# A change to a kernel

A Trainium2 kernel in raw Bass. Each change is traced through the code before it is run; then its result is given, and at the end why.

## The inputs

From the reference program:

~~~python
kernel_name = 'mk_lm_tower_d4_tok_ids768_r4_a88902'
~~~

The reference program's inputs, by name, type and shape:

~~~text
x: int32 [16, 128]
L0_tok_token_emb_table: float32 [119547, 192]
L0_tok_token_type_emb_table: float32 [2, 192]
L0_tok_full_position_emb_table: float32 [128, 192]
L0_attn_Wq: float32 [192, 192]
L0_attn_bq: float32 [192]
L0_attn_Wk: float32 [192, 192]
L0_attn_bk: float32 [192]
L0_attn_Wv: float32 [192, 192]
L0_attn_bv: float32 [192]
L0_ffn_router_w: float32 [16, 192]
L0_ffn_w1: float32 [192, 3072]
L0_ffn_w2: float32 [3072, 192]
L1_attn_norm_w: float32 [192]
L1_attn_norm_b: float32 [192]
L1_attn_in_w: float32 [768, 192]
L1_attn_conv_w: float32 [384, 4]
L1_attn_conv_b: float32 [384]
L1_attn_xproj_w: float32 [44, 384]
L1_attn_dt_w: float32 [384, 12]
L1_attn_dt_b: float32 [384]
L1_attn_A_log: float32 [384, 16]
L1_attn_D: float32 [384]
L1_attn_out_w: float32 [192, 384]
L1_ffn_Wr: float32 [8, 192]
L1_ffn_W1: float32 [8, 768, 192]
L1_ffn_b1: float32 [8, 768]
L1_ffn_W2: float32 [8, 192, 768]
L1_ffn_b2: float32 [8, 192]
L1_ffn_sW1: float32 [768, 192]
L1_ffn_sb1: float32 [768]
L1_ffn_sW2: float32 [192, 768]
L1_ffn_sb2: float32 [192]
L2_attn_w_qkv: float32 [576, 192]
L2_attn_b_qkv: float32 [576]
L2_attn_w_proj: float32 [192, 192]
L2_attn_b_proj: float32 [192]
L2_ffn_P: float32 [8, 192, 16]
L2_ffn_C: float32 [8, 64, 16]
L2_ffn_W1: float32 [8, 64, 16, 32]
L2_ffn_b1: float32 [8, 64, 32]
L2_ffn_W2: float32 [8, 64, 32, 16]
L2_ffn_b2: float32 [8, 64, 16]
L2_ffn_G1: float32 [128, 64]
L2_ffn_g1b: float32 [64]
L2_ffn_G2: float32 [64, 192]
L2_ffn_g2b: float32 [192]
L3_attn_w_qkv: float32 [192, 2304]
L3_attn_scale: float32 [12]
L3_attn_w_out: float32 [768, 192]
L3_attn_b_out: float32 [192]
L3_ffn_switch_w: float32 [192, 8]
L3_ffn_switch_b: float32 [8]
L3_ffn_w1: float32 [8, 192, 768]
L3_ffn_b1: float32 [8, 768]
L3_ffn_w2: float32 [8, 768, 192]
L3_ffn_b2: float32 [8, 192]
~~~

## The kernel

This version passes the check below. Parts that the changes do not touch are left out, as marked.

~~~python
from contextlib import ExitStack
import concourse.bass as bass
from concourse import mybir
F32 = mybir.dt.float32
BF16 = mybir.dt.bfloat16
I32 = mybir.dt.int32
I16 = mybir.dt.int16
BF16_ONE = 0x3F80
ALU = mybir.AluOpType
ACT = mybir.ActivationFunctionType
AX = mybir.AxisListType
P = 128
NB = 16
D = 192
DC = 96
NG = 4
GS = NB // NG
GT = GS * P
T = NB * P
# ... lines 20 to 25 left out
        self.eng, self.sem, self.base, self.n = eng, sem, 0, 0
    def round(self, i, per_round, before=0):
# ... lines 28 to 30 left out
    def end_round(self, before=0):
# ... lines 32 to 35 left out
    def step(self, ins):
        self.n += 1
        ins.then_inc(self.sem, 1)
        self.eng.wait_ge(self.sem, self.base + self.n)
# ... lines 40 to 50 left out
    def sb(self, name, shape, dt=F32):
        return self.ctx.enter_context(self.nc.sbuf_tensor(f"{self.name}_{name}", shape, dt))
    def psum(self, name, shape, dt=F32):
        return self.ctx.enter_context(self.nc.psum_tensor(f"{self.name}_{name}", shape, dt))
    def sem(self, name):
        self.sems.append(self.nc.alloc_semaphore(f"{self.name}_{name}"))
        return self.sems[-1]
# ... lines 58 to 61 left out
def embed_stage(nc, m, a):
    with Stage(nc, "emb") as s:
# ... lines 64 to 71 left out
        ids_in, consts_in, rows_in = s.sem("ids_in"), s.sem("consts_in"), s.sem("rows_in")
# ... lines 73 to 84 left out
        def _(pool):
            pool.wait_ge(ids_in, 16)
            for b in range(NB):
                nc.gpsimd.indirect_dma_start(
                    m.h[:, b, :], None, a["table"],
                    bass.IndirectOffsetOnAxis(ap=ids[:, b:b + 1], axis=0)).then_inc(rows_in, 16)
# ... lines 91 to 96 left out
        def _(v):
# ... lines 98 to 104 left out
            v.wait_ge(rows_in, 16 * NB)
# ... lines 106 to 130 left out
def norm_stage(nc, m, a, name, src=None, router=None, n_routes=0, affine=None, want_xn=False, add_src=False):
    src = m.h if src is None else src
    with Stage(nc, name) as s:
        sq = s.sb("sq", [P, NB, D])
        tot, runs = s.sb("tot", [P, NB]), s.sb("runs", [P, NB, D // 16])
# ... lines 136 to 139 left out
        rows = [s.sb(f"rows{i}", [P, GS, D]) for i in range(2)]
        cols = [s.sb(f"cols{i}", [DC, 2, GT]) for i in range(2)]
        turned = [s.psum(f"turned{i}", [P, 2, 512]) for i in range(2)]
# ... lines 143 to 228 left out
        def _(act):
            act.wait_ge(var_ready, 1)
            nc.scalar.activation(std[:], var[:], ACT.Sqrt).then_inc(std_ready, 1)
            with act.Fori(0, NG // 2) as i:
                for k in range(2):
# ... lines 234 to 237 left out
                    nc.scalar.activation(cols[k][:], turned[k][0:DC], ACT.Copy).then_inc(cols_ready[k], 1)
# ... lines 239 to 247 left out
        def _(pool):
            with pool.Fori(0, NG // 2) as i:
                for k in range(2):
                    g = 2 * i + k
                    if want_xn:
                        pool.wait_ge(rows_ready[k], i + 1)
                        nc.gpsimd.tensor_copy(m.xn[:, bass.ds(g * GS, GS), :], rows[k][:]).then_inc(rows_kept[k], 1)
                    pool.wait_ge(cols_ready[k], i + 1)
                    nc.gpsimd.tensor_copy(m.xt[:, :, bass.ds(g * GT, GT)], cols[k][:]).then_inc(cols_kept[k], 1)
# ... lines 257 to 312 left out
def experts_stage(nc, m, a, name, tiles, func, w1, w2):
    E, NT = len(tiles), sum(tiles)
    NUP = 3
    assert NT % NUP == 0
    with Stage(nc, name) as s:
# ... lines 318 to 329 stand in the diff
        @block.sync
# ... lines 331 to 344 stand in the diff
        @block.tensor
        def _(pe):
            pe.wait_ge(w_in, 32)
            with pe.Fori(0, NG) as g:
                pe.wait_ge(xg_ready, g + 1)
                def up_products(e):
                    for f in range(sum(tiles[:e]), sum(tiles[:e + 1])):
                        pe.wait_ge(h_ready, g * NT + f + 1)
# ... lines 353 to 355 left out
                        last.then_inc(up_ready, 1)
                def down_products(e):
                    f0 = sum(tiles[:e])
                    pe.wait_ge(h_ready, NUP + g * NT + f0 + tiles[e])
# ... lines 360 to 364 left out
                    last.then_inc(dn_ready, 1)
# ... lines 366 to 371 left out
        def _(act):
            act.wait_ge(w_in, 32)
            act.sem_inc(h_ready, NUP)
            with act.Fori(0, NG) as g:
                for e in range(E):
                    act.wait_ge(dn_ready, g * E + max(e - 1, 0))
                    for f in range(tiles[e]):
                        k = sum(tiles[:e]) + f
                        act.wait_ge(up_ready, g * NT + k + 1)
                        nc.scalar.activation(ht[e % 2][:, f, :], up[k % NUP][:], func).then_inc(h_ready, 1)
        @block.vector
        def _(v):
            with v.Fori(0, NG) as g:
                for e in range(E):
                    v.wait_ge(dn_ready, g * E + e + 1)
                    v.wait_ge(dn_added, g * E + e)
                    for t in range(GS):
                        at = m.h[:, bass.ds(g * GS + t, 1), :].rearrange("p a d -> p (a d)")
                        gate = m.gate[:, bass.ds(g * GS + t, 1), e:e + 1].rearrange("p a d -> p (a d)")
                        last = nc.vector.scalar_tensor_tensor(at, dn[e % 2][:, t, 0:D], gate, at, ALU.mult, ALU.add)
                    last.then_inc(dn_added, 1)
E3, F3 = 8, 6
# ... lines 394 to 401 stand in the diff
        w2 = s.sb("w2", [P, E3, W2_COLS])
        sw1 = s.sb("sw1", [DC, 2, F3, P])
        sw2 = s.sb("sw2", [P, F3, D])
        sb1 = s.sb("sb1", [P, F3])
        sb2 = s.sb("sb2", [1, D])
        shared = s.sb("shared", [P, 2, 2, F3, P])
        w1c = [shared[0:KX, i] for i in range(2)]
        w2c = [s.sb(f"w2c{i}", [P, F3 + 1, D]) for i in range(2)]
# ... lines 410 to 415 stand in the diff
        picked_bf = s.sb("picked_bf", [P, E3, NB], BF16)
        upto = s.sb("upto", [P, E3, NB])
        ahead = s.sb("ahead", [P, E3, NB], BF16)
# ... lines 419 to 422 left out
        place = [s.sb(f"place{k}", [P, NB]) for k in range(2)]
        place_i = [s.sb(f"place_i{k}", [P, NB], I32) for k in range(2)]
        share = [s.sb(f"share{k}", [P, NB]) for k in range(2)]
# ... lines 426 to 432 stand in the diff
               s.sb("sht", [P, F3, GT])]
        o = [s.sb(f"o{i}", [P, D]) for i in range(ORING)]
        up = [s.psum(f"up{i}", [P, 512]) for i in range(4)]
# ... lines 436 to 481 stand in the diff
            pool.wait_ge(s_dn, GS)
            for i in range(NT3):
                e = pool.value_load(expert_i[0:1, i:i + 1], min_val=0, max_val=E3 - 1)
                if i >= 1:
                    pool.wait_ge(w2_ready, i)
                if i >= 2:
                    pool.wait_ge(up_ready, 2 * (i - 1))
                nc.gpsimd.tensor_copy(w1c[i % 2].rearrange("k c f p -> k (c f p)"),
                                      w1[:, bass.ds(e, 1), :].rearrange("k a c -> k (a c)")).then_inc(w1_ready, 1)
                pool.wait_ge(w1_ready, i + 1)
# ... lines 492 to 507 stand in the diff
                for f in range(F3):
                    j = g * F3 + f
                    if j >= 4:
                        pe.wait_ge(s_h, j - 3)
# ... lines 512 to 514 left out
                    last.then_inc(s_up, 1)
            def shared_down(g):
                pe.wait_ge(s_h, F3 * (g + 1))
                for t in range(GS):
                    j = g * GS + t
                    if j >= 2:
                        pe.wait_ge(s_added, j - 1)
# ... lines 522 to 525 left out
                    last.then_inc(s_dn, 1)
            def turn(i):
                pe.wait_ge(rows_in[i % XRING], 16 * (i // XRING + 1))
# ... lines 529 to 532 left out
                last.then_inc(turned, 1)
            def up_products(i):
                pe.wait_ge(kept_x, i + 1)
                pe.wait_ge(w1_ready, i + 1)
                if i >= 2:
                    pe.wait_ge(h_ready, 2 * (i - 1))
                for f in range(F3):
# ... lines 540 to 543 left out
                    if f in (3, F3 - 1):
                        last.then_inc(up_ready, 1)
            def down_products(i):
                pe.wait_ge(h_ready, 2 * (i + 1))
                pe.wait_ge(w2_ready, i + 1)
                if i >= 2:
                    pe.wait_ge(o_ready, i - 1)
# ... lines 551 to 553 left out
                last.then_inc(dn_ready, 1)
            pe.wait_ge(split, 1)
# ... lines 556 to 565 left out
            pe.wait_ge(s_added, GS * EARLY)
# ... lines 567 to 574 left out
            pe.wait_ge(h_ready, 2 * NT3)
            pe.wait_ge(o_ready, NT3)
# ... lines 577 to 582 left out
        def _(act):
            def keep_shared(g):
                if g >= 2:
                    act.wait_ge(s_dn, GS * (g - 1))
                for f in range(F3):
                    j = g * F3 + f
                    act.wait_ge(s_up, j + 1)
                    nc.scalar.activation(sht[g % 2][:, f, :], up[j % 4][:], ACT.Relu, bias=sb1[:, f:f + 1])\
                        .then_inc(s_h, 1)
# ... lines 592 to 594 left out
            for i in range(NT3):
                if i >= 2:
                    act.wait_ge(dn_ready, i - 1)
                for half, (f0, f1) in enumerate(((0, 4), (4, F3))):
                    act.wait_ge(up_ready, 2 * i + half + 1)
                    nc.scalar.activation(ht[i % 2][:, f0:f1, :].rearrange("p f t -> p (f t)"),
                                         up[i % 2 * 2 + half][:, 0:(f1 - f0) * P], ACT.Relu).then_inc(h_ready, 1)
            for g in range(EARLY, NG):
                keep_shared(g)
        @block.vector
        def _(v):
            c = Chain(v, dve)
            chosen, gate = m.chosen[:], m.gate[:, :, 0:E3]
# ... lines 608 to 617 stand in the diff
            v.sem_inc(split, 1)
            v.wait_ge(counted, 1)
            c.step(nc.vector.tensor_tensor(upto[:], along(marks[:], 1, by_expert),
# ... lines 621 to 627 left out
            for k in range(2):
                c.step(nc.vector.scalar_tensor_tensor(mine[:], chosen, float(k), slot[:].rearrange("p e t -> p t e"),
                                                      ALU.is_equal, ALU.mult))
                c.step(nc.vector.tensor_reduce(place[k][:], mine[:], AX.X, ALU.add))
                c.step(nc.vector.tensor_copy(place_i[k][:], place[k][:]))
                v.sem_inc(placed, 1)
            ids = [1, NT3, E3]
            c.step(nc.vector.tensor_tensor(past[:], along(tiles[:], 2, ids), along(ends[0:1, :], 1, ids), ALU.is_ge))
            c.step(nc.vector.tensor_reduce(expert[:], past[:], AX.X, ALU.add))
            c.step(nc.vector.tensor_scalar(expert_i[:], expert[:], float(E3 - 1), None, ALU.min))
            v.sem_inc(tiles_known, 1)
# ... lines 639 to 644 stand in the diff
                    v.wait_ge(s_dn, j + 1)
                    nc.vector.scalar_tensor_tensor(m.h[:, j, :], dn[j % 2][:, 0:D], 0.2, m.h[:, j, :],
                                                   ALU.mult, ALU.add).then_inc(s_added, 1)
            def keep_x(i):
                v.wait_ge(turned, i + 1)
                if i >= 2:
                    v.wait_ge(up_ready, 2 * (i - 1))
                nc.vector.tensor_copy(xs[i % 2][0:DC], tr[:, 0:2 * P].rearrange("k (c t) -> k c t", c=2))\
                    .then_inc(kept_x, 1)
            def keep_o(i):
                v.wait_ge(dn_ready, i + 1)
                if i >= ORING:
                    v.wait_ge(stored[i % ORING], 16 * (i // ORING))
                nc.vector.tensor_tensor(o[i % ORING][:], dn[i % 2][:, 0:D], w2c[i % 2][:, F3, :], ALU.add)\
                    .then_inc(o_ready, 1)
            v.wait_ge(cleared, 2)
            for g in range(EARLY):
                add_shared(g)
            keep_x(0)
            for i in range(NT3):
                if i + 1 < NT3:
                    keep_x(i + 1)
                if i:
                    keep_o(i - 1)
            keep_o(NT3 - 1)
# ... lines 670 to 678 stand in the diff
def retention_stage(nc, m, a, scratch):
    with Stage(nc, "ret") as s:
        wq = s.sb("wq", [DC, 2, HG * P])
        wk = s.sb("wk", [DC, 2, HG * P])
# ... lines 683 to 698 left out
        back = s.sb("back", [P, NB, D])
# ... lines 700 to 704 left out
        o_ready, rs_ready, mean_ready = s.sem("o_ready"), s.sem("rs_ready"), s.sem("mean_ready")
        rsq_ready, var_ready, eps_added = s.sem("rsq_ready"), s.sem("var_ready"), s.sem("eps_added")
        std_ready, normed, stored = s.sem("std_ready"), s.sem("normed"), s.sem("stored")
# ... lines 708 to 710 left out
        def _(sp):
# ... lines 712 to 714 left out
            with sp.Fori(0, NB) as b:
                sp.wait_ge(normed, b + 1)
                sp.dma_start(scratch[bass.ds(b, 1)].rearrange("b h s d -> s (b h) d"), o[:]).then_inc(stored, 16)
            sp.wait_ge(stored, 16 * NB)
# ... lines 719 to 721 left out
        def _(pool):
            with pool.Fori(0, NB) as b:
                pool.wait_ge(proj_ready, b)
                nc.gpsimd.tensor_copy(xs[:], m.xt[:, :, bass.ds(b * P, P)]).then_inc(xs_ready, 1)
        @block.tensor
        def _(pe):
# ... lines 728 to 749 left out
            def outputs(b, par):
# ... lines 751 to 757 left out
                last.then_inc(o_ready, 1)
# ... lines 759 to 782 left out
        def _(v):
# ... lines 784 to 791 left out
            def sequence(b, par, more=True):
# ... lines 793 to 802 left out
                v.wait_ge(o_ready, b + 1)
                v.wait_ge(stored, 16 * b)
# ... lines 805 to 825 left out
            v.wait_ge(back_in, 16)
            nc.vector.tensor_tensor(m.h[:], m.h[:], back[:], ALU.add)
CAP = int(1.25 * T / 8)
SLOT_P, SLOT_T = 108, 3
# ... lines 830 to 838 stand in the diff
        w2 = s.sb("w2", [P, E7 * F7, D])
        b1 = s.sb("b1", [P, E7 * F7])
        b2 = s.sb("b2", [P, E7, D])
        base = s.sb("base", [P, E7])
# ... lines 843 to 845 left out
        p_row = s.sb("p_row", [P, T])
        route = s.sb("route", [P, NB, E7], BF16)
        above = [s.sb(f"above{i}", [P, T], BF16) for i in range(N_ABOVE)]
        level = [s.sb(f"level{i}", [P, P], BF16) for i in range(2)]
        count = s.sb("count", [P, NB, E7])
# ... lines 851 to 855 left out
        slot_in, slot_out = s.sb("slot_in", [P, NB], I32), s.sb("slot_out", [P, NB], I32)
        zero = s.sb("zero", [SLOT_P, NB * E7])
        rows = [s.sb(f"rows{i}", [SLOT_P, SLOT_T, D]) for i in range(3)]
        xs = [s.sb(f"xs{i}", [DC, 2, SLOTS]) for i in range(2)]
        ht = [s.sb(f"ht{i}", [P, F7, SLOTS]) for i in range(2)]
        o = [s.sb(f"o{i}", [SLOT_P, SLOT_T, D]) for i in range(2)]
        y = s.sb("y", [P, NB, D])
        up = [s.psum(f"up{i}", [P, 512]) for i in range(2)]
# ... lines 864 to 870 stand in the diff
             "turned copied key_out key_in consts_in zeroed w_in compared counted placed scattered "
             "turned_x kept_x up_ready h_ready dn_ready o_ready dve").split())
        rows_in = [s.sem(f"rows_in{i}") for i in range(3)]
        stored = [s.sem(f"stored{i}") for i in range(2)]
# ... lines 875 to 877 left out
        def _(sp):
# ... lines 879 to 889 left out
            sp.dma_start(w2[:], a["L3_w2"]).then_inc(w_in, 16)
            sp.wait_ge(scattered, 16 * NB)
            for e in range(E7 + 2):
                if e < E7:
                    if e >= 3:
                        sp.wait_ge(turned_x, e - 2)
                    sp.dma_start(rows[e % 3][:].rearrange("p t d -> p (t d)"), x_rows[e]).then_inc(rows_in[e % 3], 16)
                if e >= 2:
                    sp.wait_ge(o_ready, e - 1)
                    sp.dma_start(o_rows[e - 2], o[e % 2][:].rearrange("p t d -> p (t d)"))\
                        .then_inc(stored[e % 2], 16)
        @block.gpsimd
        def _(pool):
# ... lines 903 to 909 stand in the diff
                pool.wait_ge(stored[i], 16 * E7 // 2)
            for b in range(NB):
                nc.gpsimd.indirect_dma_start(y[:, b, :], None, m.out_scratch,
                                             bass.IndirectOffsetOnAxis(ap=slot_out[:, b:b + 1], axis=0))\
                    .then_inc(y_in[b], 16)
        @block.tensor
        def _(pe):
            nc.tensor.transpose(col_ps[0:NB, 0:P], m.prob_max[:], m.ident[:]).then_inc(turned, 1)
            pe.wait_ge(zeroed, 1)
            nc.tensor.matmul(cnt_ps[:, 0:NB * E7], m.ones[0:SLOT_P, :], zero[:], start=True, stop=False)
            for j in range(NB):
                pe.wait_ge(compared, j + 1)
                for t in range(NB):
                    last = nc.tensor.matmul(cnt_ps[:, t * E7:(t + 1) * E7], above[j % N_ABOVE][:, t * P:(t + 1) * P],
# ... lines 924 to 926 left out
            def turn(e):
                pe.wait_ge(rows_in[e % 3], 16 * (e // 3 + 1))
# ... lines 929 to 935 left out
            def up_products(e):
                pe.wait_ge(kept_x, e + 1)
                for f in range(F7):
                    k = e * F7 + f
                    if k >= 2:
                        pe.wait_ge(h_ready, k - 1)
# ... lines 942 to 944 left out
                    last.then_inc(up_ready, 1)
            def down_products(e):
                pe.wait_ge(h_ready, F7 * (e + 1))
                if e >= 2:
                    pe.wait_ge(o_ready, e - 1)
# ... lines 950 to 954 left out
                last.then_inc(dn_ready, 1)
# ... lines 956 to 966 left out
        def _(act):
            act.wait_ge(turned, 1)
            nc.scalar.activation(p_col[:], col_ps[0:NB, 0:P], ACT.Copy).then_inc(copied, 1)
            act.wait_ge(w_in, 64)
            for e in range(E7):
                if e >= 2:
                    act.wait_ge(dn_ready, e - 1)
                for f in range(F7):
                    k = e * F7 + f
                    act.wait_ge(up_ready, k + 1)
                    nc.scalar.activation(ht[e % 2][:, f, :], up[k % 2][:, 0:SLOTS], ACT.Gelu, bias=b1[:, k:k + 1])\
                        .then_inc(h_ready, 1)
        @block.vector
        def _(v):
# ... lines 981 to 1009 left out
            nc.vector.tensor_copy(slot_in[:], rank[:]).then_inc(placed, 1)
# ... lines 1011 to 1016 left out
            def keep_x(e):
                v.wait_ge(turned_x, e + 1)
                if e >= 2:
                    v.wait_ge(up_ready, F7 * (e - 1))
                nc.vector.tensor_copy(xs[e % 2][:], tr[:, :, 0:SLOTS]).then_inc(kept_x, 1)
            def keep_o(e):
                v.wait_ge(dn_ready, e + 1)
                if e >= 2:
                    v.wait_ge(stored[e % 2], 16 * (e // 2))
                nc.vector.tensor_tensor(o[e % 2][:], dn[e % 2][0:SLOT_P, 0:SLOT_T, 0:D],
                                        along(b2[0:SLOT_P, e, :], 1, [SLOT_P, SLOT_T, D]), ALU.add).then_inc(o_ready, 1)
# ... lines 1028 to 1039 left out
SS, SR, SM, SH, SG = 8, 16, 64, 32, 64
SK = 4
ET = P // SH
HT = SM // ET
# ... lines 1044 to 1055 left out
        self.eng, self.sem, self.n = eng, sem, 0
# ... lines 1057 to 1062 left out
    def step(self, ins):
        self.need(self.mark(ins))
# ... lines 1065 to 1080 left out
def codes_stage(nc, m, a):
    with Stage(nc, "cod") as s:
# ... lines 1083 to 1088 left out
        w2 = s.sb("w2", [P, SS * HT, SR])
# ... lines 1090 to 1098 left out
        wp = s.sb("wp", [P, GS * SS * NBLK, 32], BF16)
        total = s.sb("total", [P, GS * SS])
        z_part = [s.sb(f"z_part{i}", [P, 2, GT], BF16) for i in range(NPART)]
# ... lines 1102 to 1108 stand in the diff
        b2 = comb_t[:].rearrange("p h t -> p (h t)")[:, 0:2 * SS * 32].rearrange("p (n r) -> p n r", r=32)
        w1 = wt[1][:].rearrange("p n t -> p (n t)").bitcast(F32).rearrange("p (h f) -> p h f", h=2)
        w1_part = [hp[i][:].rearrange("p j t -> p (j t)").bitcast(BF16).rearrange("p (h f) -> p h f", h=2)
# ... lines 1112 to 1117 left out
        names = ("w_in p_in w1_in w1_split first_ready first_kept zeroed misc_ready misc_kept z_high z_low z_rest_ready z_mid "
                 "shifted exped weighted w_high w_rest w_mid w_low up_ready gate_ready h_ready gated downed "
                 "comb_kept b2_ready dve act_own").split()
        (w_in, p_in, w1_in, w1_split, first_ready, first_kept, zeroed, misc_ready, misc_kept, z_high, z_low, z_rest_ready, z_mid,
# ... lines 1122 to 1141 left out
        def _(pool):
            nc.gpsimd.memset(wp[:], 0.0).then_inc(zeroed, 1)
            pool.wait_ge(zeroed, 1)
            nc.gpsimd.memset(last_h[SG:SG + 1, :], 1.0).then_inc(zeroed, 1)
        @block.tensor
        def _(pe):
# ... lines 1148 to 1170 left out
            def turn_w(g, i, bank, ready):
# ... lines 1172 to 1175 left out
                turned = bank[:].bitcast(BF16)
# ... lines 1177 to 1200 left out
            def unit(g, k, j):
                u = g * UNITS + k * QS + j
                sub, f = QS * (k // HT) + j, code_of(k, j)
                if u >= BANKS:
                    pe.wait_ge(h_ready, u - BANKS + 1)
                nc.tensor.matmul(up[u % BANKS][:], w1r[:, sub, f * P:(f + 1) * P], zr[g % 2][:, sub, :],
                                 start=True, stop=True).then_inc(up_ready, 1)
# ... lines 1208 to 1278 left out
        def _(act):
# ... lines 1280 to 1313 left out
            def unit(g, k, j):
                u, step = g * UNITS + k * QS + j, g * STEPS + k
                sub, f = QS * (k // HT) + j, code_of(k, j)
                act.wait_ge(up_ready, u + 1)
                if step >= HOLD:
                    act.wait_ge(downed, step - HOLD + 1)
                nc.scalar.activation(hp[step % HOLD][:, j, :], up[u % BANKS][:], ACT.Gelu_apprx_tanh,
                                     bias=b1[:, sub * HT + f:sub * HT + f + 1]).then_inc(h_ready, 1)
# ... lines 1322 to 1329 left out
            for i in range(N_W):
# ... lines 1331 to 1338 left out
                if i == 3 * N_W // 4:
                    act.wait_ge(zeroed, 2)
# ... lines 1341 to 1383 left out
        def _(v):
            own = Own(v, dve)
            full = [P, SS, SM]
            maxed, cleared, found, chosen, inverted = ([0] * GS for _ in range(5))
# ... lines 1388 to 1433 left out
            def unit(g, k, j):
                u, step = g * UNITS + k * QS + j, g * STEPS + k
                v.wait_ge(h_ready, u + 1)
# ... lines 1437 to 1513 left out
DI, DS, DT, TAPS = 2 * D, 16, 12, 4
MC = DI // P
MS = 4
MT = MS * P
# ... lines 1518 to 1520 left out
C_ROWS, B_ROW, DT_ROW = (0, 32, 64), 16, 96
CP = 96
# ... lines 1523 to 1533 left out
def mamba_stage(nc, m, a):
    NIT = ROUNDS_M * DS
    with Stage(nc, "mam") as s:
# ... lines 1537 to 1547 left out
        u = [s.sb(f"u{i}", [P, MC, MT]) for i in range(2)]
        dbl = s.sb("dbl", [P, MT])
        c_part = [s.sb(f"c_part{i}", [CP, MT], BF16) for i in range(2)]
        c_mid = s.sb("c_mid", [CP, MT], BF16)
        c_rest = s.sb("c_rest", [CP, MT])
        delta = [s.sb(f"delta{i}", [P, MC, MT]) for i in range(2)]
        du = [s.sb(f"du{i}", [P, MC, MT]) for i in range(2)]
# ... lines 1555 to 1561 stand in the diff
        c_ps = s.psum("c_ps", [P, MT])
        misc = s.psum("misc", [P, MT])
        first_bank = [da[:, c, :] for c in range(MC)] + [ysum[:, c, :] for c in range(MC)] + [c_ps[:], misc[:]]
        names = ("w_in decay_ready padded cleared first_ready first_kept misc_ready misc_kept "
                 "dbl_kept c_rest_ready c_mid_ready c_low b_out exp_soft soft_ready delta_ready "
                 "du_ready drive_ready exp_ready scanned c_ready weighted summed finished").split()
        (w_in, decay_ready, padded, cleared, first_ready, first_kept, misc_ready, misc_kept,
# ... lines 1569 to 1613 left out
        def _(pool):
# ... lines 1615 to 1618 left out
            def c_lowest(r):
                pool.wait_ge(c_mid_ready, r + 1)
                rows = slice(C_ROWS[2], CP)
# ... lines 1622 to 1662 left out
        def _(pe):
# ... lines 1664 to 1681 left out
            def to_dt(r, c, bank, ready):
                pe.wait_ge(dbl_kept, r + 1)
                rows = slice(DT_ROW, DT_ROW + DT)
# ... lines 1685 to 1761 left out
        def _(act):
# ... lines 1763 to 1776 left out
            def mid_c(r):
                act.wait_ge(c_rest_ready, r + 1)
                rows = slice(C_ROWS[2], CP)
                nc.scalar.activation(c_mid[rows, :], c_rest[rows, :], ACT.Copy)
                rows = slice(C_ROWS[1], C_ROWS[2])
                nc.scalar.activation(c_part[r % 2][rows, :], c_rest[rows, :], ACT.Copy).then_inc(c_mid_ready, 1)
# ... lines 1783 to 1790 left out
            def decays(it, c):
# ... lines 1792 to 1794 left out
                if n == 0:
                    act.wait_ge(cleared, MC * r + c + 1)
# ... lines 1797 to 1842 left out
        def _(v):
# ... lines 1844 to 1855 left out
            def weight(it):
# ... lines 1857 to 1859 left out
                nc.vector.tensor_tensor(x[:], x[:], along(c_ps[:], 1, [P, MC, MT]), ALU.mult).then_inc(weighted, 1)
# ... lines 1861 to 1872 left out
            for c in range(MC):
                clear(c, 0).then_inc(cleared, 1)
            for r in range(ROUNDS_M):
                for n in range(DS):
# ... lines 1877 to 1879 left out
                    if n == DS - 1 and r + 1 < ROUNDS_M:
                        v.wait_ge(scanned, MC * (it + 1))
                        for c in range(MC):
                            clear(c, 1 - r % 2).then_inc(cleared, 1)
# ... lines 1884 to 1899 left out
def attention_stage(nc, m, a):
    BH = 3
    with Stage(nc, "att") as s:
# ... lines 1903 to 1954 left out
        def _(pe):
            pe.wait_ge(w_in, 112)
            def scores(b, first=False):
# ... lines 1958 to 1975 left out
                for i in range(HP):
                    for j in range(2):
                        rows = slice(HD3 * j, HD3 * (j + 1))
# ... lines 1979 to 2012 left out
        def _(act):
# ... lines 2014 to 2027 left out
            def back(b, k):
# ... lines 2029 to 2106 left out
def quant_weights_stage(nc, m, a, z):
    with Stage(nc, "qw") as s:
# ... lines 2109 to 2154 left out
        def _(v):
            c = Chain(v, dve)
            nc.vector.tensor_reduce(x_max[:], m.xn[:], AX.XY, ALU.max, apply_absolute_value=True).then_inc(x_maxed, 1)
# ... lines 2158 to 2175 left out
def quant_qkv_stage(nc, m, a, z):
    N = NQ8 // 2
    with Stage(nc, "qq") as s:
# ... lines 2179 to 2186 left out
        maxed, shared, dve, dve2 = (s.sem(n) for n in "maxed shared dve dve2".split())
        taken = [s.sem(f"taken{i}") for i in range(2)]
        turned = [s.sem(f"turned{i}") for i in range(2)]
# ... lines 2190 to 2194 left out
        def _(pool):
            with pool.Fori(0, NB // 2) as i:
                for k in range(2):
                    pool.wait_ge(turned[k], i)
# ... lines 2199 to 2201 left out
            nc.gpsimd.partition_all_reduce(all_max2[:], all_max[:], P, bass.bass_isa.ReduceOp.max).then_inc(shared, 1)
        @block.tensor
        def _(pe):
            with pe.Fori(0, NB // 2) as i:
                for k in range(2):
# ... lines 2207 to 2211 left out
                    last.then_inc(turned[k], 1)
# ... lines 2213 to 2221 left out
        def _(act):
            with act.Fori(0, NB // 2) as i:
                for k in range(2):
                    act.wait_ge(turned[k], i + 1)
# ... lines 2226 to 2261 left out
def quant_heads_stage(nc, m, a, z):
    NH, W = H0, HG * P
    with Stage(nc, "qh") as s:
# ... lines 2265 to 2286 left out
        def _(pool):
            nc.gpsimd.memset(qk8[:], 0.0).then_inc(cleared, 1)
        @block.tensor
        def _(pe):
            def scores(b):
# ... lines 2292 to 2301 left out
                for g in range(HG):
                    for j in range(HJ):
                        rows = slice(32 * j, 32 * j + HD0)
# ... lines 2305 to 2331 left out
        def _(act):
# ... lines 2333 to 2337 left out
            def back(b):
# ... lines 2339 to 2351 left out
        def _(v):
            c = Chain(v, dve)
            v.wait_ge(cleared, 1)
# ... lines 2355 to 2419 left out
def quant_out_stage(nc, m, a, z):
    with Stage(nc, "qo") as s:
# ... lines 2422 to 2432 left out
        w_in, maxed, shared, c8_ready, dve = (s.sem(n) for n in "w_in maxed shared c8_ready dve".split())
        taken = [s.sem(f"taken{i}") for i in range(2)]
        turned = [s.sem(f"turned{i}") for i in range(2)]
# ... lines 2436 to 2443 left out
        def _(pool):
            pool.wait_ge(maxed, 1)
            nc.gpsimd.partition_all_reduce(c_all[:], c_max[:], P, bass.bass_isa.ReduceOp.max).then_inc(shared, 1)
            pool.wait_ge(c8_ready, 1)
            with pool.Fori(0, NB // 2) as i:
                for k in range(2):
                    pool.wait_ge(turned[k], i)
# ... lines 2451 to 2453 left out
        def _(pe):
            with pe.Fori(0, NB // 2) as i:
                for k in range(2):
# ... lines 2457 to 2461 left out
                    last.then_inc(turned[k], 1)
# ... lines 2463 to 2470 left out
        def _(act):
            with act.Fori(0, NB // 2) as i:
                for k in range(2):
                    act.wait_ge(turned[k], i + 1)
# ... lines 2475 to 2521 left out
def consts():
    import numpy as np
    i = np.arange(P)
    c = {
        "ident": np.eye(P, dtype=np.float32),
        "ones": np.ones((P, P), np.float32),
        "earlier": (i[:, None] < i[None, :]).astype(np.float32),
        "decay": (1.0 / (1.0 + np.abs(i[:, None] - i[None, :]).astype(np.float32))).astype(np.float32),
        "mean_w": np.full((P, P), 1.0 / (P * HD0), np.float32),
    }
    c["later"] = (i[None, :] > i[:, None]).astype(np.int16) * BF16_ONE
# ... lines 2533 to 2538 stand in the diff
    for n in range(DS):
        for at in C_ROWS:
            pick[at + n, n] = BF16_ONE
    c["M_pick"] = pick
    c["diag"] = np.where(np.eye(P), BIG, -BIG).astype(np.float32)
    for name, which in (("sel_z", 0), ("sel_w", 1)):
        sel = np.zeros((4, 2 * SR, 4, NPART, len(PAIRS), SR), np.int16)
# ... lines 2546 to 2550 left out
    sel = np.zeros((4, 4, EB, 4, 2, ET, SH), np.int16)
# ... lines 2552 to 2559 left out
def layout(x):
    import numpy as np
    def rows(v):
        return np.broadcast_to(v, (P,) + v.shape).copy()
    def turned(w):
# ... lines 2565 to 2588 left out
    w2 = x["L1_ffn_W2"].transpose(2, 0, 1).reshape(F3, P, E3, D).transpose(1, 2, 0, 3)
# ... lines 2590 to 2667 left out
class Held:
    pass
def tower(nc, a, out, stages):
# ... lines 2671 to 2677 stand in the diff
        m.bf_ident = s.sb("bf_ident", [P, P], BF16)
        m.logits = s.sb("logits", [P, NB, 16])
        m.gate = s.sb("gate", [P, NB, 16])
        m.prob_max = s.sb("prob_max", [P, NB])
# ... lines 2682 to 2689 stand in the diff
        with Stage(nc, "store") as st:
            stored = st.sem("stored")
            block = st.block()
            @block.sync
            def _(sp):
                sp.dma_start(out.rearrange("b s d -> s b d"), m.h[:]).then_inc(stored, 16)
                sp.wait_ge(stored, 16)
# ... lines 2697 to 2708 left out
~~~

## The check

Each version is built for the chip and then run in the instruction-level simulator with its race detector on. The run must end, and the outputs must be finite and agree with the reference within bounds. A version can fail by a data race, a semaphore race, a deadlock, NaN or inf, wrong values, a read of memory that it has not written, or a refusal by the build. The simulator fills memory that was never written with NaN and refuses most reads of bytes that still belong to an earlier tile.

## Change 1, to the kernel above

~~~diff
--- before.py
+++ after.py
@@ -318,12 +318,11 @@
         w1_sb = s.sb("w1", [DC, 2, NT, P])
         w2_sb = s.sb("w2", [P, NT, D])
         xg = s.sb("xg", [DC, 2, GT])
-        zero = s.sb("zero", [P, CLEAR])
         ht = [s.sb(f"ht{i}", [P, max(tiles), GT]) for i in range(2)]
         up = [s.psum(f"up{i}", [P, 512]) for i in range(NUP)]
         dn = [s.psum(f"dn{i}", [P, GS, 256]) for i in range(2)]
         w_in, xg_ready = s.sem("w_in"), s.sem("xg_ready")
-        zeroed, cleared = s.sem("zeroed"), s.sem("cleared")
+        cleared = s.sem("cleared")
         up_ready, h_ready = s.sem("up_ready"), s.sem("h_ready")
         dn_ready, dn_added = s.sem("dn_ready"), s.sem("dn_added")
         block = s.block()
@@ -331,14 +330,11 @@
         def _(sp):
             sp.dma_start(w1_sb[:], a[w1]).then_inc(w_in, 16)
             sp.dma_start(w2_sb[:], a[w2]).then_inc(w_in, 16)
-            sp.wait_ge(zeroed, 1)
-            place = m.slot_scratch.rearrange("(p r) d -> p (r d)", p=P)
-            for i in range(N_CLEAR):
-                sp.dma_start(place[:, i * CLEAR:(i + 1) * CLEAR], zero[:]).then_inc(cleared, 16)
-            sp.wait_ge(cleared, 16 * N_CLEAR)
+            place, fresh = (x.rearrange("(p r) d -> p (r d)", p=P) for x in (m.slot_scratch, a["slot_fresh"]))
+            sp.dma_start(place, fresh).then_inc(cleared, 16)
+            sp.wait_ge(cleared, 16)
         @block.gpsimd
         def _(pool):
-            nc.gpsimd.memset(zero[:], 0.0).then_inc(zeroed, 1)
             with pool.Fori(0, NG) as g:
                 pool.wait_ge(up_ready, g * NT)
                 nc.gpsimd.tensor_copy(xg[:], m.xt[:, :, bass.ds(g * GT, GT)]).then_inc(xg_ready, 1)
@@ -394,8 +390,9 @@
 NT3 = 2 * NB + E3
 KX = DC + 1
 W1_COLS, W2_COLS = 2 * F3 * P, (F3 + 1) * D
-XRING, ORING = 4, 3
-EARLY = 2
+XRING, ORING = 6, 4
+EARLY = 3
+XW = D + 1
 def grouped_stage(nc, m, a):
     with Stage(nc, "gr") as s:
         w1 = s.sb("w1", [KX, E3, W1_COLS])
@@ -410,6 +407,7 @@
         later = s.sb("later", [P, P], BF16)
         marks = s.sb("marks", [P, NB])
         tiles = s.sb("tiles", [1, NT3])
+        homes = s.sb("homes", [P, 2, NB], I32)
         runs = s.sb("runs", [P, E3, NB])
         ones_bf = s.sb("ones_bf", [P, P], BF16)
         picked = s.sb("picked", [P, E3, NB])
@@ -426,7 +424,7 @@
         past = s.sb("past", [1, NT3, E3])
         expert = s.sb("expert", [1, NT3])
         expert_i = s.sb("expert_i", [1, NT3], I32)
-        rows = [s.sb(f"rows{i}", [P, D]) for i in range(XRING)]
+        rows = [s.sb(f"rows{i}", [P, XW]) for i in range(XRING)]
         xs = [s.sb(f"xs{i}", [KX, 2, P]) for i in range(2)]
         ht = [s.sb(f"ht{i}", [P, F3, P]) for i in range(2)]
         sht = [shared[:].rearrange("p a c f t -> p (a c f t)").rearrange("p (f t) -> p f t", f=F3),
@@ -436,46 +434,55 @@
         tr = s.psum("tr", [DC, 512])
         dn = [s.psum(f"dn{i}", [P, 512]) for i in range(2)]
         cnt = s.psum("cnt", [P, 512])
-        brought = [m.xn, w2[:].rearrange("p e c -> p (e c)")[:, 0:NB * D].rearrange("p (t d) -> p t d", d=D)]
+        brought = w2[:].rearrange("p e c -> p (e c)")[:, 0:2 * NB * D].rearrange("p (t k d) -> p t k d", k=2, d=D)
         (const_in, small_in, w1_in, w2_in, placed, tiles_known, counted, split, cleared, scattered, turned, kept_x,
-         w1_ready, w2_ready, up_ready, h_ready, dn_ready, o_ready, s_up, s_h, s_dn, s_added, dve) = (s.sem(n) for n in (
+         homed, w1_ready, w2_ready, up_ready, h_ready, dn_ready, o_ready, s_up, s_h, s_dn, s_added, dve) = (s.sem(n) for n in (
              "const_in small_in w1_in w2_in placed tiles_known counted split cleared scattered turned kept_x "
-             "w1_ready w2_ready up_ready h_ready dn_ready o_ready s_up s_h s_dn s_added dve").split())
+             "homed w1_ready w2_ready up_ready h_ready dn_ready o_ready s_up s_h s_dn s_added dve").split())
         rows_in = [s.sem(f"rows_in{i}") for i in range(XRING)]
         stored = [s.sem(f"stored{i}") for i in range(ORING)]
         back = [s.sem(f"back{b}") for b in range(NB)]
         block = s.block()
-        x_rows = m.slot_scratch[0:NT3 * P].rearrange("(i p) d -> i p d", p=P)
-        o_rows = m.out_scratch[0:NT3 * P].rearrange("(i p) d -> i p d", p=P)
+        x_rows = m.slot_scratch.rearrange("(i p) d -> i p d", p=P)
+        o_rows = m.home_scratch[0:2 * T].rearrange("(t p k) d -> t p k d", p=P, k=2)
         @block.sync
         def _(sp):
             for dst, src in ((later[:].bitcast(I16), "later"), (marks[:], "tile_marks"), (tiles[:], "tile_ids"),
-                             (runs[:], "tile_runs")):
+                             (runs[:], "tile_runs"), (homes[:], "tile_homes")):
                 sp.dma_start(dst, a[src]).then_inc(const_in, 16)
             for dst, src in ((sw1[:], "L1_sw1"), (sw2[:], "L1_sw2"), (sb1[:], "L1_sb1"), (sb2[:], "L1_sb2")):
                 sp.dma_start(dst, a[src]).then_inc(small_in, 16)
             sp.dma_start(w1[:], a["L1_w1"]).then_inc(w1_in, 16)
             sp.dma_start(w2[:], a["L1_w2"]).then_inc(w2_in, 16)
             sp.wait_ge(scattered, 32 * NB)
-            for i in range(NT3 + 3):
-                if i < NT3:
-                    if i >= XRING:
-                        sp.wait_ge(turned, i - XRING + 1)
-                    sp.dma_start(rows[i % XRING][:], x_rows[i]).then_inc(rows_in[i % XRING], 16)
-                if i >= 3:
-                    sp.wait_ge(o_ready, i - 2)
-                    sp.dma_start(o_rows[i - 3], o[i % ORING][:]).then_inc(stored[i % ORING], 16)
+            for i in range(NT3):
+                if i >= XRING:
+                    sp.wait_ge(turned, i - XRING + 1)
+                    sp.wait_ge(stored[(i - XRING) % ORING], 16 * ((i - XRING) // ORING + 1))
+                sp.dma_start(rows[i % XRING][:], x_rows[i]).then_inc(rows_in[i % XRING], 16)
+            sp.wait_ge(w2_ready, NT3)
+            for i in range(ORING):
+                sp.wait_ge(stored[i], 16 * len(range(i, NT3, ORING)))
+            for b in range(NB):
+                sp.dma_start(brought[:, b], o_rows[b]).then_inc(back[b], 16)
         @block.gpsimd
         def _(pool):
+            def send(i):
+                pool.wait_ge(o_ready, i + 1)
+                to = rows[i % XRING][:, D:D + 1].bitcast(I32)
+                nc.gpsimd.indirect_dma_start(m.home_scratch, bass.IndirectOffsetOnAxis(ap=to, axis=0),
+                                             o[i % ORING][:], None).then_inc(stored[i % ORING], 16)
             for x in xs:
                 nc.gpsimd.memset(x[DC:KX], 1.0).then_inc(cleared, 1)
             pool.wait_ge(cleared, 2)
             for k in range(2):
+                if k:
+                    pool.wait_ge(homed, k)
                 pool.wait_ge(placed, k + 1)
                 for b in range(NB):
                     nc.gpsimd.indirect_dma_start(m.slot_scratch,
                                                  bass.IndirectOffsetOnAxis(ap=place_i[k][:, b:b + 1], axis=0),
-                                                 m.xn[:, b, :], None).then_inc(scattered, 16)
+                                                 m.xw[:, b, :], None).then_inc(scattered, 16)
             pool.wait_ge(tiles_known, 1)
             pool.wait_ge(w1_in, 16)
             pool.wait_ge(w2_in, 16)
@@ -492,16 +499,11 @@
                 if i >= 2:
                     pool.wait_ge(dn_ready, i - 1)
                     pool.wait_ge(o_ready, i - 1)
+                    send(i - 2)
                 nc.gpsimd.tensor_copy(w2c[i % 2][:].rearrange("p f d -> p (f d)"),
                                       w2[:, bass.ds(e, 1), :].rearrange("p a c -> p (a c)")).then_inc(w2_ready, 1)
-            pool.wait_ge(w2_ready, NT3)
-            for i in range(ORING):
-                pool.wait_ge(stored[i], 16 * len(range(i, NT3, ORING)))
-            for b in range(NB):
-                for k in range(2):
-                    nc.gpsimd.indirect_dma_start(brought[k][:, b, :], None, m.out_scratch,
-                                                 bass.IndirectOffsetOnAxis(ap=place_i[k][:, b:b + 1], axis=0))\
-                        .then_inc(back[b], 16)
+            for i in range(NT3 - 2, NT3):
+                send(i)
         @block.tensor
         def _(pe):
             def shared_up(g):
@@ -608,10 +610,12 @@
             by_expert, by_tile = [P, E3, NB], [P, NB, E3]
             def flat(x):
                 return x.rearrange("p e t -> p (e t)")
+            home = m.xw[:, :, D].bitcast(I32)
             c.step(nc.vector.memset(ones_bf[:], 1.0))
             c.step(nc.vector.tensor_scalar(picked[:], chosen.rearrange("p t e -> p e t"), 1.5, None, ALU.is_lt))
             c.step(nc.vector.tensor_copy(picked_bf[:], picked[:]))
-            v.wait_ge(const_in, 64)
+            v.wait_ge(const_in, 80)
+            c.step(nc.vector.tensor_copy(home, homes[:, 0, :]))
             c.step(nc.vector.tensor_tensor_scan(flat(upto[:]), flat(runs[:]), flat(picked[:]), 0.0, ALU.mult, ALU.add))
             c.step(nc.vector.tensor_tensor(ahead[:], upto[:], picked[:], ALU.subtract))
             c.step(nc.vector.tensor_copy(total[:], upto[:, :, NB - 1]))
@@ -639,6 +643,8 @@
             for k in range(2):
                 c.step(nc.vector.scalar_tensor_tensor(mine[:], chosen, float(k), gate, ALU.is_equal, ALU.mult))
                 c.step(nc.vector.tensor_reduce(share[k][:], mine[:], AX.X, ALU.add))
+            v.wait_ge(scattered, 16 * NB)
+            nc.vector.tensor_copy(home, homes[:, 1, :]).then_inc(homed, 1)
             def add_shared(g):
                 for t in range(GS):
                     j = g * GS + t
@@ -670,9 +676,9 @@
             for g in range(EARLY, NG):
                 add_shared(g)
             for b in range(NB):
-                v.wait_ge(back[b], 32)
+                v.wait_ge(back[b], 16)
                 for k in range(2):
-                    c.step(nc.vector.scalar_tensor_tensor(m.h[:, b, :], brought[k][:, b, :], share[k][:, b:b + 1],
+                    c.step(nc.vector.scalar_tensor_tensor(m.h[:, b, :], brought[:, b, k], share[k][:, b:b + 1],
                                                           m.h[:, b, :], ALU.mult, ALU.add))
 H0, HD0 = 12, 16
 HG, HJ = 3, 4
@@ -830,9 +836,6 @@
 SLOTS = SLOT_P * SLOT_T
 E7, F7 = 8, 6
 N_ABOVE = 3
-N_SLOTS = max(E7 * SLOTS + T, NT3 * P)
-N_CLEAR = 6
-CLEAR = N_SLOTS * D // P // N_CLEAR
 def switch_stage(nc, m, a):
     with Stage(nc, "sw") as s:
         w1 = s.sb("w1", [DC, 2, E7 * F7, P])
@@ -864,7 +867,7 @@
         tr = s.psum("tr", [DC, 2, 512])
         dn = [s.psum(f"dn{i}", [P, 4, 256]) for i in range(2)]
         col_ps, cnt_ps = up[0], up[1]
-        x_rows = m.slot_scratch[0:E7 * SLOTS].rearrange("(e p t) d -> e p (t d)", p=SLOT_P, t=SLOT_T)
+        x_rows = m.switch_scratch[0:E7 * SLOTS].rearrange("(e p t) d -> e p (t d)", p=SLOT_P, t=SLOT_T)
         o_rows = m.out_scratch[0:E7 * SLOTS].rearrange("(e p t) d -> e p (t d)", p=SLOT_P, t=SLOT_T)
         (turned, copied, key_out, key_in, consts_in, zeroed, w_in, compared, counted, placed, scattered,
          turned_x, kept_x, up_ready, h_ready, dn_ready, o_ready, dve) = (s.sem(n) for n in (
@@ -903,7 +906,8 @@
             nc.gpsimd.memset(zero[:], 0.0).then_inc(zeroed, 1)
             pool.wait_ge(placed, 1)
             for b in range(NB):
-                nc.gpsimd.indirect_dma_start(m.slot_scratch, bass.IndirectOffsetOnAxis(ap=slot_in[:, b:b + 1], axis=0),
+                nc.gpsimd.indirect_dma_start(m.switch_scratch,
+                                             bass.IndirectOffsetOnAxis(ap=slot_in[:, b:b + 1], axis=0),
                                              m.xn[:, b, :], None).then_inc(scattered, 16)
             pool.wait_ge(placed, 2)
             for i in range(2):
@@ -1102,7 +1106,7 @@
         comb_t = s.sb("comb_t", [P, 2, GT])
         last_h = s.sb("last_h", [SG + 1, GT])
         best = m.logits[:].rearrange("p t e -> p (t e)").rearrange("p (n k) -> p n k", k=8)
-        spare = m.xn[:].rearrange("p t d -> p (t d)")
+        spare = m.xw[:].rearrange("p t d -> p (t d)")[:, 0:NB * D]
         lg = spare[:, 0:GS * SS * SM].rearrange("p (n e) -> p n e", e=SM)
         z = spare[:, GS * SS * SM:GS * SS * SM + 2 * GT].rearrange("p (h t) -> p h t", h=2)
         z_rest = ex[:].rearrange("p n e -> p (n e)")[:, GS * SS * SM - 2 * GT:].rearrange("p (h t) -> p h t", h=2)
@@ -1555,7 +1559,7 @@
         b_rows = s.sb("b_rows", [P, RING, PIECE, MT])
         st = [s.sb(f"st{i}", [P, MC, MT]) for i in range(N_ST)]
         ys = s.sb("ys", [P, 2, MC, MT])
-        spare = m.xn[:].rearrange("p t d -> p (t d)").rearrange("p (k c t) -> p k c t", k=2, t=MT)
+        spare = m.xw[:].rearrange("p t d -> p (t d)")[:, 0:NB * D].rearrange("p (k c t) -> p k c t", k=2, t=MT)
         zs, soft = spare[:, 0], spare[:, 1]
         da = s.psum("da", [P, MC, MT])
         ysum = s.psum("ysum", [P, MC, MT])
@@ -2533,6 +2537,11 @@
     c["tile_marks"] = np.broadcast_to(np.arange(NB, dtype=np.float32) * P, (P, NB)).copy()
     c["tile_ids"] = np.arange(NT3, dtype=np.float32)[None]
     c["tile_runs"] = np.broadcast_to((np.arange(NB) > 0).astype(np.float32), (P, E3, NB)).copy()
+    c["tile_homes"] = np.broadcast_to((2 * (i[:, None, None] + P * np.arange(NB)[None, None, :])
+                                       + np.arange(2)[None, :, None]), (P, 2, NB)).astype(np.int32).copy()
+    fresh = np.zeros((NT3 * P, XW), np.float32)
+    fresh.view(np.int32)[:, D] = 2 * T + np.arange(NT3 * P)
+    c["slot_fresh"] = fresh
     c["slot_base"] = np.broadcast_to(np.arange(E7, dtype=np.float32) * SLOTS, (P, E7)).copy()
     c["slot_trash"] = (E7 * SLOTS + i[:, None] + P * np.arange(NB)[None, :]).astype(np.float32)
     pick = np.zeros((CP, DS, P), np.int16)
@@ -2671,7 +2680,8 @@
     m = Held()
     with Stage(nc, "held") as s:
         m.h = s.sb("h", [P, NB, D])
-        m.xn = s.sb("xn", [P, NB, D])
+        m.xw = s.sb("xw", [P, NB, XW])
+        m.xn = m.xw[:, :, 0:D]
         m.xt = s.sb("xt", [DC, 2, T])
         m.ident = s.sb("ident", [P, P])
         m.ones = s.sb("ones", [P, P])
@@ -2682,8 +2692,11 @@
         m.chosen = s.sb("chosen", [P, NB, 8])
         m.scratch = nc.dram_tensor("heads_scratch", [NB, H0, P, HD0], F32).ap()
         m.b_scratch = nc.dram_tensor("b_scratch", [2, DS, MT], F32).ap()
-        m.slot_scratch = nc.dram_tensor("slot_scratch", [N_SLOTS, D], F32).ap()
-        m.out_scratch = nc.dram_tensor("out_scratch", [N_SLOTS, D], F32).ap()
+        m.slot_scratch = nc.dram_tensor("slot_scratch", [NT3 * P, XW], F32).ap()
+        m.home_scratch = nc.dram_tensor("home_scratch", [2 * T + NT3 * P, D], F32).ap()
+        m.switch_scratch = m.slot_scratch.rearrange("r d -> (r d)")[0:(E7 * SLOTS + T) * D]\
+            .rearrange("(r d) -> r d", d=D)
+        m.out_scratch = nc.dram_tensor("out_scratch", [E7 * SLOTS, D], F32).ap()
         m.key_scratch = nc.dram_tensor("key_scratch", [NB, P], F32).ap()
         for stage in stages:
             stage(nc, m, a)
~~~

### Trace

1. The hunks in order.
- `experts_stage`: `zero` and `zeroed` go; one DRAM-to-DRAM DMA copies `slot_fresh` into `m.slot_scratch`; `cleared` is waited at 16.
- Constants: `XRING, ORING = 6, 4`, `EARLY = 3`, `XW = 193`.
- `grouped_stage` buffers: `homes` [P,2,16] int32, `rows` widen to `XW`, `brought` becomes one view of `w2`, new semaphore `homed`.
- Sync block: row loads wait on `turned` and `stored`; the read-back is plain DMA from `m.home_scratch`.
- Pool block: `send(i)` scatters `o` by an index held in `rows[..][:, D]`; the input scatter sends `m.xw`.
- Vector block: two copies into `home`, `const_in` at 80, `back[b]` at 16.
- `switch_stage`: uses `m.switch_scratch`, an alias of the slot scratch.
- `codes_stage`, `mamba_stage`: `spare` is the first `NB*D` elements of `m.xw`.
- `consts`, `tower`: `tile_homes`, `slot_fresh`, `m.xw`, new DRAM shapes.

2. Shapes and ranges. `NT3 = 40`, so the slot scratch is 5120 rows of 193; per partition 40·193 = 7720 contiguous elements on both sides. The switch view takes (8·324 + 2048)·192 = 890880 of 988160 elements. `brought` takes 6144 of 8·1344 = 10752 elements of `w2`. Homes run 0..4095, pad rows carry 4096..9215, and `home_scratch` has 9216 rows, so indices are unique and in range. `(t p k)` gives row 256t + 2p + k, equal to `2*(p + 128 t) + k`. `spare` is still 3072 elements. `const_in` has five DMAs, 80.

3. The `home` column. Is it written before the first scatter reads it? The copy of `homes[:, 0, :]` is a `c.step`, which waits for completion, and precedes `v.sem_inc(placed, 1)`; the pool waits `placed >= 1`. The copy is int32 to int32 with values below 2^24, exact. The second copy follows `v.wait_ge(scattered, 16 * NB)` = 256. Can round-1 increments fill that count? Round 1 is issued only after `pool.wait_ge(homed, 1)`, and `homed` rises only after the copy, so 256 means all sixteen round-0 scatters landed. The sync wait at 512 is the full total. No cycle: `placed` reaches 2 before the vector engine blocks.

4. The sync loop and its semaphores. i = 6 waits `turned >= 1`, `stored[0] >= 16` (send 0 read `rows[0]`). i = 10 waits `stored[0] >= 32`, send 4, slot 4. i = 39 waits `stored[1] >= 144`, send 33, slot 3. Can `stored[0]` pass 16 before the sync engine waits for 16? Send 4 needs `o_ready >= 5`, and `keep_o(4)` waits `stored[0] >= 16`, so the sends on one semaphore never overlap. The last wait is 160 on each of four, ten sends each. `brought` overwrites `w2` after `w2_ready >= 40`, when every copy out of `w2` has finished. The index read in `send(i)` follows `rows_in` through `turned`, `kept_x`, `up_ready`, `dn_ready`, `o_ready`.

5. Is there a cycle through `send`? In pool trip i, `send(i-2)` needs `o_ready >= i-1`, that is `keep_o(i-2)`, which the vector engine issues after `keep_x(i)`, which needs `turn(i)` and load i. Load i needs send i-6, issued in trip i-4. `keep_o(i-2)` needs send i-6 as well. Both lie behind. The order of `turn`, `up_products` and `down_products` in the tensor loop is left out; with six slots, `turn(j)` needs, through its load, `keep_o(j-6)`, which leaves slack.

6. `EARLY = 3`, buffer `sht[0]`. It aliases `shared`, as do `w1c[0]` and `w1c[1]`: `shared` is 2·2·6·128 = 3072 elements, and `sht[0]` is 6·512 = 3072, the whole of it. `keep_shared(g)` writes `sht[g % 2]`. Before the change the early groups were 0 and 1, so `sht[0]` was used once, and `pool.wait_ge(s_dn, GS)` = 4 meant the four down products of group 0 had read it. Groups 2 and 3 ran after the tile loop. Now group 2 is early and writes `sht[0]` again.

7. Is `pool.wait_ge(s_dn, GS)` adjusted? It stands at line 482 of the unchanged code, directly after the hunk whose context ends with `pool.wait_ge(w2_in, 16)`, and the next hunk starts ten lines later; no hunk touches it. So in trip 0 the pool writes `w1c[0]` (partitions 0..96, elements 0..1535 of `shared`) once `s_dn >= 4`, with `tiles_known`, `w1_in`, `w2_in` met; trip 0 has no further wait before this write. In `keep_shared(2)` the scalar engine waits `s_dn >= GS * (2 - 1)` = 4, the same value, and `s_up >= 13`, then writes `sht[0][:, 0, :]`, elements 0..511 on all partitions; f = 1, 2 cover 512..1535.

8. Does anything order the two writes? The pool's earlier waits (`placed`, `homed`, `tiles_known`) are all raised by the vector engine before `add_shared(0)`, so they carry nothing of group 2. The scalar engine waits on no pool semaphore; its `s_up` comes from `shared_up(2)`, whose printed waits are on `s_h` only. The lines that issue the early groups on the tensor and scalar engines are left out (556–565, 592–594), but the printed `for g in range(EARLY, NG): keep_shared(g)`, `pe.wait_ge(s_added, GS * EARLY)` = 12 and the vector `for g in range(EARLY)` place group 2 before the tile loop. The pool copy and the activation therefore write the same SBUF bytes unordered, and `shared_down(2)` reads them unordered against the pool copy. Trip 1 repeats this on elements 1536..3071: its wait `w2_ready >= 1` is the pool's own. The Trainium skill, "Trainium Architecture — The Big Picture", states that engines run in parallel and are ordered only by semaphores. This is a data race present on every schedule.

9. Space. `m.xw` adds 64 B; `homes` 128 B; `rows` go from 4·768 to 6·772, +1560 B; `o` adds 768 B; about 2.5 KiB. Printed large tiles: `w1` 49152, `w2` 43008, `sw1` 6144, `sw2` 4608, `shared` 12288, `sht` 12288, `w2c` 10752, `ht` 6144, `rows` 4632, `o` 3072, `xs` 2048, held `h`, `xw`, `xt` 41024: 195160 B, plus small tiles, against about 212992 B. The full total cannot be formed; roughly 10 KiB remain.

10. Remaining places. The switch stage reads unscattered slot rows through the 192-wide view; they hold zeros, token rows or small int bit patterns, all finite and written. The removed `zeroed` wait guarded only `zero`. Column D of `m.xw` is written in step 3 before any scatter reads it; later `spare` writes over it come in other stages. The `XY` reduce over strided `m.xn` skips that column. How `turn` slices the wider `rows` is left out.

11. Weighing. Counts, ranges and the ring waits close. The builder's acceptance of the strided index column and the space total remain small unknowns that would come first. The one certain fault is the overlap of `w1c` with `sht[0]` for group 2, unguarded by `s_dn >= 4`; wrong values would follow, but the race detector meets the unordered writes earlier. The forecast is a data race.

Verdict before the run: it fails with a data race (chance of passing: 5 in 100).

### Result

The version failed with a data race.

~~~text
RaceCondition: Single-core race (core 0)
WRITE(gr_shared) without proper synchronization with prior op WRITE(gr_shared) which is Pool instruction #265, but this WRITE is only synchronized with Pool instructions through #232.
Prior Instruction I-7452 :  PL TensorCopy out=[dt.float32@gr_shared_set:[[3072, 97], [1, 1536]]] in=[dt.float32@gr_w1_set:R[Pool_tmp_7457][[12288, 97], [1, 1536]]]  update:S[gr_w1_ready]++1
Current Instruction I-10069 : ACT Activation wait:S[gr_s_up]>=13 out=[dt.float32@gr_shared_set:[[3072, 128], [1, 512]]] in=[dt.float32@gr_up0_set:[[512, 128], [1, 512]], dt.float32@gr_sb1_set:[[6, 128], [1, 1]], 1, 0] func=ActivationFunctionType.Relu  update:S[gr_s_h]++1
~~~

## Trying a fix

Step 7 found this fault. Pool's I-7452 writes `w1c[0]`, 97 partitions by 1536 elements; Activation's I-10069, behind `s_up >= 13`, writes `sht[0][:, 0, :]` for group 2. `EARLY = 3` set it off. The copies must wait for group 2's last read, `s_dn >= GS * EARLY` = 12.

~~~diff
--- before.py
+++ after.py
@@ -487,5 +487,5 @@
             pool.wait_ge(w1_in, 16)
             pool.wait_ge(w2_in, 16)
-            pool.wait_ge(s_dn, GS)
+            pool.wait_ge(s_dn, GS * EARLY)
             for i in range(NT3):
                 e = pool.value_load(expert_i[0:1, i:i + 1], min_val=0, max_val=E3 - 1)
~~~

At `s_dn >= 12` all early down products have read `sht`, so every activation into `sht[0]` precedes both `w1c` copies; the late group 3 uses `sht[1]`. The early groups need no `w1_ready`, and the vector engine adds them before `keep_x(0)`, so no cycle appears. No count or buffer grows. What remains is a fault that the early stop hid, in the home column, the sends or the switch view; the traced waits close there. Chance of passing: 86 in 100.

The patched version passed the check.

The run confirms that the larger wait ends the race, and it met no second fault in the simulator; the patched version was not run on a chip. It cures the fault, since `s_dn >= 12` covers the last early read of `sht[0]`. It gives up the overlap of the first `w1c` copies with shared group 1, which the wait at 4 allowed; their overlap with group 2 was the race itself. "The early groups need no `w1_ready`" rests partly on left-out lines 556 to 565 (tensor engine) and 592 to 594 (scalar engine). A separate `sht[0]`, 12288 B, is another cure if space allows.

## Why change 1 failed

The Trainium skill, "Trainium Architecture — The Big Picture", gives the rule: engines run in parallel and only semaphores order them. The kernel before the change had the alias and the wait too. There group 2 followed the tile loop, whose last scalar wait, `up_ready >= 80`, came from `up_products(39)`, behind `w1_ready >= 40`.

A chip would be harmed too: the activation can overwrite the copied weights, or the copy can overwrite activations before `shared_down(2)` reads them (not run).

The trace in hindsight. Steps 6 to 8 decided it. Step 8 inferred the place of group 2 without the left-out issue lines, and the message bears it out. Step 5 rested on the left-out order of `turn`, `up_products` and `down_products` in the tensor loop, step 10 on the left-out body of `turn` and the unprinted stage order, and "roughly 10 KiB remain" in step 9 was a guess; the printed sum leaves about 17,700 B before small tiles. The failing run already settles the build doubts of step 11: space and index column were accepted. The patched version keeps the new rings and `EARLY = 3`, so they run to the end in the simulator. The further overlaps of step 8, trip 1 and `shared_down(2)`, share the cause and go with the same wait, which stands before every trip.

To carry over. When a constant moves more groups ahead of a loop, list the buffer each moved group writes, follow its aliases, and recount the waits that hand those bytes to another engine, unchanged waits included.
